# A change to a kernel

A Trainium2 kernel in raw Bass. Each change is traced through the code before it is run; then its result is given, and at the end why.

## The inputs

From the reference program:

~~~python
kernel_name = 'mk_gnn_resnorm_d1_gnn_r8_8cd8c2'
_drawn_inputs = setup_inputs
def setup_inputs(seed: int=0):
    np.random.seed(seed)
    _w = jnp.asarray
    def _rec_inputs():
        import jax
        import jax.numpy as jnp
        _gk = jax.random.key(seed)
        x = -0.000202 + 1 * jax.random.normal(jax.random.fold_in(_gk, 1), (6250, 128), jnp.float32)
        _s = jax.random.randint(jax.random.fold_in(_gk, 2), (100000,), 0, 6250, jnp.int32)
        _d = jax.random.randint(jax.random.fold_in(_gk, 3), (100000,), 0, 6250, jnp.int32)
        _loop = jnp.arange(6250, dtype=jnp.int32)
        src = jnp.concatenate([_s, _d, _loop])
        dst = jnp.concatenate([_d, _s, _loop])
        _o = jnp.argsort(dst, stable=True)
        src = src[_o]
        dst = dst[_o]
        edge_attr_128 = -6.47781e-05 + 0.999943 * jax.random.normal(jax.random.fold_in(_gk, 11), (206250, 128), jnp.float32)
        return (x, src, dst, edge_attr_128)
    x, src, dst, edge_attr_128 = _rec_inputs()
    def _L0_gnn_setup():
        import jax, jax.numpy as jnp
        import numpy as np
        N_NODES = 6250
        N_EDGES = 200000
        F = 128
        UNITS = 128
        def leaky_relu2(x):
            return jnp.where(x > 0, x, 0.2 * x)
        def glorot(key, shape):
            lim = np.sqrt(6.0 / (shape[0] + shape[1]))
            return jax.random.uniform(key, shape, jnp.float32, -lim, lim)
        key = jax.random.key(seed)
        ks = jax.random.split(key, 8)
        node = jax.random.normal(ks[0], (N_NODES, F), jnp.float32)
        edge = jax.random.normal(ks[1], (N_EDGES, F), jnp.float32)
        edge_index = jax.random.randint(ks[2], (N_EDGES, 2), 0, N_NODES, jnp.int64)
        W_lin = glorot(ks[3], (F, UNITS))
        b_lin = jnp.zeros((UNITS,), jnp.float32)
        W_att = glorot(ks[4], (2 * F, UNITS))
        b_att = jnp.zeros((UNITS,), jnp.float32)
        w_alpha = glorot(ks[5], (UNITS, 1))
        return {'node': node, 'edge': edge, 'edge_index': edge_index, 'W_lin': W_lin, 'b_lin': b_lin, 'W_att': W_att, 'b_att': b_att, 'w_alpha': w_alpha}
    _L0_gnn_all = _L0_gnn_setup()
    _L0_gnn_in = {k: v for k, v in _L0_gnn_all.items() if k in ('W_lin', 'b_lin', 'W_att', 'b_att', 'w_alpha')}
    del _L0_gnn_all
    return {'x': x, 'src': src, 'dst': dst, 'edge_attr_128': edge_attr_128, 'L0_gnn_W_lin': _L0_gnn_in['W_lin'], 'L0_gnn_b_lin': _L0_gnn_in['b_lin'], 'L0_gnn_W_att': _L0_gnn_in['W_att'], 'L0_gnn_b_att': _L0_gnn_in['b_att'], 'L0_gnn_w_alpha': _L0_gnn_in['w_alpha']}
def setup_inputs(seed=0):
    import zlib
    import numpy as np
    out = dict(_drawn_inputs(seed))
    spreads = {'L0_gnn_b_lin': (0.0, 0.1), 'L0_gnn_b_att': (0.0, 0.8)}
    factors = {}
    for name, (base, spread) in spreads.items():
        noise = np.random.default_rng([zlib.crc32(name.encode()), seed]).standard_normal(out[name].shape)
        drawn = base * np.exp(spread * noise) if base else spread * noise
        out[name] = jnp.asarray(drawn.astype(out[name].dtype))
    for name, factor in factors.items():
        out[name] = (out[name] * factor).astype(out[name].dtype)
    return out
~~~

## The kernel

This version passes the check below. Parts that the changes do not touch are left out, as marked.

~~~python
from contextlib import ExitStack
import concourse.bass as bass
from concourse import mybir
F32 = mybir.dt.float32
BF16 = mybir.dt.bfloat16
I32 = mybir.dt.int32
U16 = mybir.dt.uint16
ALU = mybir.AluOpType
ACT = mybir.ActivationFunctionType
AX_X = mybir.AxisListType.X
P = 128
BIG = float(2.0 ** 100)
LOW = float(2.0 ** 90)
EPS = 1e-5
SLOPE = 0.2
def gnn_kernel(nc, x, src, dst, w_lin, b_lin, w_att, b_att, w_alpha, out):
    N, F = x.shape
    E = src.shape[0]
    NB = -(-N // P)
    TAIL = N - (NB - 1) * P
    T = -(-E // P)
    FULL = E // T
    REST = E - FULL * T
    WIDTH = 2048
    PIECE = WIDTH // 2
    LOCAL = WIDTH.bit_length() - 1
    PHASES = LOCAL + P.bit_length() - 1
    SROWS = E // WIDTH
    SREST = E - SROWS * WIDTH
    C = 4
    CHUNK = C * P
    PER = 4
    UNIT = CHUNK // PER
    NUNITS = (E + NB * (UNIT - 1)) // UNIT
    NCH = -(-NUNITS // PER)
    SLOTS = 14
    AHEAD = 4
    U = 8
    HALF = U // 2
    R = 2 * F + 1
    BODIES = (NCH - AHEAD - 1) // U
    PAD_ROW = NB * P
    PAD_PLACES = NB * (UNIT - 1)
    PROWS = -(-PAD_PLACES // WIDTH)
    PC = PROWS * WIDTH // P
    EDGE_ROWS = SROWS + 1
    SENDER_BITS = 13
    MARK = 1 << 30
# ... lines 49 to 52 left out
    RUNS = 2 * (PHASES - LOCAL)
    def phase_of(run):
        return LOCAL + (run + 1) // 2
# ... lines 56 to 64 left out
    PAD_AT = ends_in[0]
    assert starts_in[0] == PAD_AT == 0
    table = nc.dram_tensor("qv_table", [NB * P + 1, 2 * F], F32, kind="Internal").ap()
    pads_dram = nc.dram_tensor("pads", [P, PC], F32, kind="Internal").ap()
    blocks_dram = nc.dram_tensor("unit_blocks", [1, SLOTS * P], I32, kind="Internal").ap()
    with ExitStack() as ctx:
        def sb(name, shape, dt):
            return ctx.enter_context(nc.sbuf_tensor(name, shape, dt))
        def psum(name, shape, dt):
            return ctx.enter_context(nc.psum_tensor(name, shape, dt))
        def sem(name):
            return ctx.enter_context(nc.semaphore(name))
        identf = sb("identf", [P, P], F32)
        identb = sb("identb", [P, P], BF16)
        other = sb("other", [P, P], BF16)
        part_f = sb("part_f", [P, 1], F32)
        onesf = sb("onesf", [P, P], F32)
        part_i = sb("part_i", [P, 1], I32)
        bit_i = sb("bit_i", [P, LOCAL], I32)
        sign_of = sb("sign_of", [P, PHASES - LOCAL], F32)
        past_edges = sb("past_edges", [P, 1], F32)
        tail_sign = sb("tail_sign", [P, 1], F32)
        x_sb = sb("x_sb", [P, NB, F], F32)
        w3 = sb("w3", [P, 3 * F], F32)
        bias3 = sb("bias3", [1, 3 * F], F32)
# ... lines 90 to 94 left out
        xT = sb("xT", [P, 2, P], F32)
        qv_out = sb("qv_out", [P, 2, 2 * F], F32)
        parts_mem = sb("parts_mem", [P, NB * 3 * F], BF16)
        sums = sb("sums", [P, NB, F + 1], F32)
        keys_i = sb("keys_i", [P, 2, WIDTH], I32)
        keys = keys_i[:].bitcast(F32)
        recv_mem = sb("recv_mem", [P, SLOTS * P], I32)
        recv, blocks_all = recv_mem[:, 0:T], recv_mem
        lanes = sb("lanes", [P, WIDTH], BF16)
        lane_rows = sb("lane_rows", [P, WIDTH], BF16)
        block_of, counting = lanes[:, 0:T], lane_rows[:, 0:T]
        signs = sb("signs", [P, NB + 1], F32)
        thresholds = sb("thresholds", [P, NB + 1], F32)
        block_i = sb("block_i", [P, NB + 1], I32)
        sign_sums = sb("sign_sums", [P, NB + 1], F32)
        twice = sb("twice", [P, NB], F32)
        edges_of = sb("edges_of", [P, NB], F32)
        nb_f = sb("nb_f", [P, NB], F32)
        nb_i = sb("nb_i", [P, NB], I32)
        ends = sb("ends", [P, NB], F32)
# ... lines 115 to 118 left out
        pad_up = sb("pad_up", [P, PC], F32)
        pad_turn = sb("pad_turn", [P, PC], F32)
        pad_sign = sb("pad_sign", [P, PC], F32)
        pad_block = sb("pad_block", [P, 2, PC], F32)
        unit_i = sb("unit_i", [P, SLOTS], I32)
        unit_no = sb("unit_no", [P, SLOTS], F32)
        passed = sb("passed", [P, SLOTS, NB], F32)
        blk_f = sb("blk_f", [P, SLOTS], F32)
        blk_i = sb("blk_i", [P, SLOTS], I32)
        senders = sb("senders", [P, WIDTH], I32)
        lane_bits = keys_i[:, 1 - ends_in[-1], :]
        blocks = sb("blocks", [1, SLOTS * P], I32)
        fresh = sb("fresh", [P, SLOTS * P], F32)
        peaks = sb("peaks", [P, 1 + SLOTS * P], F32)
        index = sb("index", [P, U, C], I32)
        rows = sb("rows", [P, U, C, R], F32)
        onehotT = sb("onehotT", [P, 4, CHUNK], BF16)
        leaky = sb("leaky", [P, 2, CHUNK], F32)
        unit_low = sb("unit_low", [P, PER], F32)
# ... lines 138 to 140 left out
        recip = sb("recip", [P, NB], F32)
        offset = sb("offset", [P, NB], F32)
        spare = keys.rearrange("p a w -> p (a w)")
        weightsT = spare[:, 0:2 * CHUNK].rearrange("p (s e) -> p s e", s=2)
        weights = spare[:, 2 * CHUNK:4 * CHUNK].rearrange("p (s e) -> p s e", s=2)
        sloped = spare[:, 4 * CHUNK:6 * CHUNK].rearrange("p (s e) -> p s e", s=2)
        stats = spare[:, 0:6 * NB].rearrange("p (b s) -> p b s", s=6)
        moments = spare[:, 6 * NB:8 * NB].rearrange("p (b s) -> p b s", s=2)
        turned_ps = psum("turned_ps", [P, WIDTH], F32)
        lane_rows_ps = turned_ps[:, 0:2 * CHUNK].bitcast(BF16)
        spread_ps = turned_ps[:, 0:CHUNK]
        weights_ps = turned_ps[:, CHUNK:2 * CHUNK]
        totals = turned_ps[:, 3 * CHUNK:4 * CHUNK]
        unit_sums_ps = turned_ps[:, 2 * CHUNK:4 * CHUNK].rearrange("p (i c) -> p i c", i=PER)[:, :, 0:F + 1]
        hidden_ps = psum("hidden_ps", [P, 2, CHUNK], F32)
        masked_ps = psum("masked_ps", [P, 2, CHUNK], F32)
        p_parts = parts_mem[:].rearrange("p (b s f) -> p b s f", s=3, f=F)
        elu_work = parts_mem[:].bitcast(F32)[:, 0:NB * F].rearrange("p (b f) -> p b f", f=F)
        p_f32 = sums[:, :, 0:F]
        senders_at = senders[:].rearrange("q (c p) -> q p c", p=P)
        lanes_at = lanes[:].rearrange("q (c p) -> q p c", p=P)
        filled = sem("filled")
        consts = sem("consts")
        consts_v = sem("consts_v")
# ... lines 165 to 176 left out
        run_done = sem("run_done")
# ... lines 178 to 190 left out
        pad_row_ready = sem("pad_row_ready")
        pad_stored = sem("pad_stored")
        w_cols_ready = sem("w_cols_ready")
        unpacked = sem("unpacked")
        lessened = sem("lessened")
        split = sem("split")
        indexed = sem("indexed")
        gathered = [sem(f"gathered{r}") for r in range(U)]
        lanes_ready = sem("lanes_ready")
        lane_rows_ps_done = sem("lane_rows_ps_done")
        lane_rows_ready = sem("lane_rows_ready")
        fresh_ready = sem("fresh_ready")
        spread_done = sem("spread_done")
        onehotT_ready = sem("onehotT_ready")
        hidden_done = sem("hidden_done")
        sloped_ready = sem("sloped_ready")
        leaky_ready = sem("leaky_ready")
        masked_done = sem("masked_done")
        ones_ready = sem("ones_ready")
        unit_low_ready = sem("unit_low_ready")
        new_low_ready = sem("new_low_ready")
        old_low_ready = sem("old_low_ready")
# ... lines 213 to 230 left out
        PAIRS_X = NB // 2
        assert NB % 2 == 1
        SLICES = PHASES - LOCAL
        BY = NB // SLICES
        LEAD = 2
        FILLS = 10
        assert SLICES * BY == NB
        SPLITS = [[(0, 0), (1, 0)], [(2, 0), (0, 1)], [(3, 0), (1, 1)], [(4, 0), (5, 0), (2, 1)],
                  [(6, 0), (3, 1), (4, 1)], [(5, 1), (6, 1)]]
        ALL_SPLITS = sum(len(step) for step in SPLITS)
        assert len(SPLITS) == PHASES - LOCAL - 1 and ALL_SPLITS == 2 * SLICES
        BATCHES = [(0, 3), (3, 6), (6, 7)]
        LAST_V = 3
        assert BATCHES[-1][1] * BY == NB
        def chunks(eng, step, of_half=None):
            def body(i, n):
                for j in range(n):
                    if of_half is None:
                        step(i, j)
                    else:
                        if j % HALF == 0:
                            of = of_half(i, j)
                        step(i, j, of[j % HALF * PER:(j % HALF + 1) * PER])
# ... lines 254 to 257 left out
        def blocks_of(engine, i, first, n):
            return nc.values_load_multi_w_load_instructions(
                blocks[:, bass.ds((i * U + first) * PER, n * PER)], engines=(engine,), min_val=0, max_val=NB - 1,
                skip_runtime_bounds_check_because="they are counts of blocks, clamped to NB - 1")[1]
        def place(i, j):
            return i * (U // C) + j // C, j % C * C
        def past(k, n):
            return not isinstance(k, int) or k >= n
        def real(k):
            return not isinstance(k, int) or k < NCH
        block = ctx.enter_context(nc.Block())
        @block.sync
        def _(sp):
            LAST = 96
            sp.dma_start(recv[0:LAST, :], src[0:LAST * T].rearrange("(p c) -> p c", c=T)).then_inc(edges_in, 16)
            for s, a in enumerate((src, dst)):
                sp.dma_start(keys_i[0:LAST, s, :],
                             a[0:LAST * WIDTH].rearrange("(p c) -> p c", c=WIDTH)).then_inc(edges_in, 16)
            sp.wait_ge(filled, 2)
            sp.dma_start(recv[LAST:FULL, :], src[LAST * T:FULL * T].rearrange("(p c) -> p c", c=T)).then_inc(edges_in, 16)
            sp.dma_start(recv[FULL:FULL + 1, 0:REST],
                         src[FULL * T:E].rearrange("(p c) -> p c", p=1)).then_inc(edges_in, 16)
            for s, a in enumerate((src, dst)):
                sp.dma_start(keys_i[LAST:SROWS, s, :],
                             a[LAST * WIDTH:SROWS * WIDTH].rearrange("(p c) -> p c", c=WIDTH)).then_inc(edges_in, 16)
                sp.dma_start(keys_i[SROWS:SROWS + 1, s, 0:SREST],
                             a[SROWS * WIDTH:E].rearrange("(p c) -> p c", p=1)).then_inc(edges_in, 16)
            sp.wait_ge(filled, 4)
            sp.dma_start(w3[:, 0:F], w_att[0:F, :]).then_inc(weights_in, 16)
            sp.dma_start(w3[:, F:2 * F], w_att[F:2 * F, :]).then_inc(weights_in, 16)
            sp.dma_start(w3[:, 2 * F:3 * F], w_lin).then_inc(weights_in, 16)
            sp.dma_start(bias3[0:1, 0:F], b_att.rearrange("(a d) -> a d", a=1)).then_inc(weights_in, 16)
            sp.dma_start(bias3[0:1, 2 * F:3 * F], b_lin.rearrange("(a d) -> a d", a=1)).then_inc(weights_in, 16)
            sp.dma_start(w_row[:], w_alpha.rearrange("d a -> a d")).then_inc(weights_in, 16)
            sp.dma_start(w_col[:], w_alpha).then_inc(weights_in, 16)
            sp.dma_start(x_sb[:, 0:NB - 1, :],
                         x[0:(NB - 1) * P, :].rearrange("(b p) f -> p b f", p=P)).then_inc(x_in, 16)
            sp.dma_start(x_sb[0:TAIL, NB - 1, :], x[(NB - 1) * P:N, :]).then_inc(x_in, 16)
            def store_rows(b, j):
                sp.wait_ge(qv_ready, b + 1)
                sp.dma_start(table[bass.ds(b * P, P), :], qv_out[:, j, :]).then_inc(qv_stored[j], 16)
            with sp.Fori(0, PAIRS_X) as i:
                for j in (0, 1):
                    store_rows(i * 2 + j, j)
            store_rows(NB - 1, 0)
            sp.wait_ge(pad_row_ready, 3)
            sp.dma_start(table[PAD_ROW:PAD_ROW + 1, :], pad_row[:]).then_inc(pad_stored, 16)
            sp.wait_ge(blk_ready, 1)
            sp.dma_start(blocks_dram.rearrange("a (p g) -> (a p) g", g=SLOTS), blk_i[:]).then_inc(blk_stored, 16)
            sp.wait_ge(blk_stored, 16)
            sp.dma_start(blocks[:], blocks_dram).then_inc(blk_loaded, 16)
            sp.dma_start(blocks_all[:], blocks_dram.to_broadcast([P, SLOTS * P])).then_inc(blk_loaded, 16)
            for first, end in BATCHES:
                last = min(end * BY, NB - LAST_V)
                sp.wait_ge(normed_a, last)
                sp.dma_start(out[first * BY * P:last * P, :].rearrange("(b p) f -> p b f", p=P),
                             x_sb[:, first * BY:last, :]).then_inc(stored, 16)
            sp.wait_ge(normed_v, LAST_V)
            sp.dma_start(out[(NB - LAST_V) * P:(NB - 1) * P, :].rearrange("(b p) f -> p b f", p=P),
                         x_sb[:, NB - LAST_V:NB - 1, :]).then_inc(stored, 16)
            sp.dma_start(out[(NB - 1) * P:N, :], x_sb[0:TAIL, NB - 1, :]).then_inc(stored, 16)
            sp.wait_ge(qv_stored[0], 16 * (PAIRS_X + 1))
            sp.wait_ge(qv_stored[1], 16 * PAIRS_X)
            sp.wait_ge(stored, 16 * (len(BATCHES) + 2))
        @block.gpsimd
        def _(pool):
            g = nc.gpsimd
            g.iota(block_i[:], pattern=[[1, NB + 1]], base=0, channel_multiplier=0).then_inc(consts, 1)
            g.iota(part_i[:], pattern=[[0, 1]], base=0, channel_multiplier=1).then_inc(consts, 1)
            g.iota(pad_i[:], pattern=[[1, PC]], base=0, channel_multiplier=PC).then_inc(consts, 1)
            g.iota(unit_i[:], pattern=[[1, SLOTS]], base=0, channel_multiplier=SLOTS).then_inc(consts, 1)
            pool.wait_ge(filled, 7)
            for t, one in ((identf, 1.0), (identb, 1.0), (other, 0.0)):
                g.affine_select(out=t[:], in_=t[:], compare_op=ALU.not_equal, fill=one, base=0,
                                pattern=[[-1, P]], channel_multiplier=1).then_inc(consts, 1)
            pool.wait_ge(pads_ready, 1)
            g.dma_start(pads_dram, pad_turn[:]).then_inc(pads_stored, 16)
            pool.wait_ge(pads_stored, 16)
            g.dma_start(keys[EDGE_ROWS:EDGE_ROWS + PROWS, PAD_AT, :],
                        pads_dram.rearrange("p c -> (p c)").rearrange("(q w) -> q w", w=WIDTH)).then_inc(pads_in, 16)
            pool.wait_ge(split, 1 + ALL_SPLITS)
            g.memset(sums[:], 0.0).then_inc(cleared, 1)
            pool.wait_ge(qv_stored[0], 16 * (PAIRS_X + 1))
            pool.wait_ge(qv_stored[1], 16 * PAIRS_X)
            pool.wait_ge(pad_stored, 16)
            def gather(i, j):
                k = i * U + j
                pool.wait_ge(indexed, k + 1)
                if past(k, U):
                    pool.wait_ge(chunk_sums_done, k - U + 1)
                pool.nop(nofuse=True)
                for c in range(C):
                    g.indirect_dma_start(
                        out=rows[:, j, c, 0:2 * F], out_offset=None, in_=table,
                        in_offset=bass.IndirectOffsetOnAxis(ap=index[:, j, c:c + 1], axis=0),
                    ).then_inc(gathered[j], 16)
            chunks(pool, gather)
        @block.scalar
        def _(act):
            a = nc.scalar
            act.wait_ge(prepared, 2)
            act.wait_ge(consts_v, 3)
            def count_pass(b):
                act.wait_ge(signed, b + 1)
                at = bass.ds(b + 1, 1)
                a.activation(counting, block_of, ACT.Sign, bias=thresholds[:, at],
                             accum_out=signs[:, at]).then_inc(signed, 1)
            act.wait_ge(x_in, 32)
            def stage_x(b, j):
                if past(b, 2):
                    act.wait_ge(xT_ps, b - 1)
                a.activation(x_turn[:, j, :], x_sb[:, bass.ds(b, 1), :].rearrange("p a f -> p (a f)"),
                             ACT.Copy).then_inc(x_staged, 1)
            def copy_xT(b, j):
                act.wait_ge(xT_ps, b + 1)
                a.activation(xT[:, j, :], masked_ps[:, j, 0:P], ACT.Copy).then_inc(xT_ready, 1)
            def copy_pqv(b, j, round):
                act.wait_ge(pqv_ps, b + 1)
                a.activation(p_f32[:, bass.ds(b, 1), :].rearrange("p a f -> p (a f)"),
                             hidden_ps[:, j, 0:F], ACT.Copy).then_inc(p_ready, 1)
                if past(b, 2):
                    act.wait_ge(qv_stored[j], round * 16)
                a.activation(qv_out[:, j, :], hidden_ps[:, j, F:3 * F], ACT.Copy).then_inc(qv_ready, 1)
# ... lines 381 to 403 left out
            def piece_out(run, h):
# ... lines 405 to 410 left out
                else:
# ... lines 412 to 415 left out
                    a.activation(outs[:, :, 1, :], ins[:, :, 1, :], ACT.Identity, scale=-1.0).then_inc(turn_out, 1)
            act.wait_ge(p_ready, NB)
            a.activation(p_parts[:, :, 0, :], p_f32, ACT.Copy).then_inc(split, 1)
            lessenings = 0
            for run in range(RUNS - 1):
                for h in (0, 1):
                    piece_out(run, h)
                if run % 2:
                    for s, part in SPLITS[run // 2]:
                        lessenings += 1
                        act.wait_ge(lessened, lessenings)
                        at = slice(s * BY, (s + 1) * BY)
                        a.activation(p_parts[:, at, part + 1, :], p_f32[:, at, :], ACT.Copy).then_inc(split, 1)
            def stage_index(i, j):
                k, r, rounds = i * U + j, j % U, i + j // U
                row, c = place(i, j)
                if past(k, U):
                    act.wait_ge(gathered[r], rounds * (16 * C))
                a.activation(index[:, r, :], senders_at[:, bass.ds(row, 1), c:c + C].rearrange("p a c -> p (a c)"),
                             ACT.Copy).then_inc(indexed, 1)
            def slope(k, j):
                act.wait_ge(hidden_done, k + 1)
                if past(k, 2):
                    act.wait_ge(leaky_ready, k - 1)
                a.activation(sloped[:, j % 2, :], hidden_ps[:, j % 2, :], ACT.Copy, scale=SLOPE).then_inc(sloped_ready, 1)
            def weigh(k, j):
                if past(k, 2):
                    act.wait_ge(weights_done, k - 1)
                act.wait_ge(new_low_ready, k + 1)
                for i in range(PER):
                    unit = slice(i * UNIT, (i + 1) * UNIT)
                    last = a.activation(weightsT[:, j % 2, unit], masked_ps[:, j % 2, unit], ACT.Exp,
                                        bias=peaks[:, bass.ds(k * PER + i + 1, 1)])
                last.then_inc(weightsT_ready, 1)
                act.wait_ge(growth_ready, k + 1)
                if past(k, 2):
                    act.wait_ge(sums_ready, (k - 1) * PER)
                a.activation(shrink[:, j % 2, :], growth[:, j % 2, :], ACT.Exp).then_inc(shrink_ready, 1)
            def copy_weights(k, j):
                act.wait_ge(weights_done, k + 1)
                if past(k, 2):
                    act.wait_ge(chunk_sums_done, k - 1)
                a.activation(weights[:, j % 2, :], weights_ps, ACT.Copy).then_inc(weights_ready, 1)
            act.wait_ge(unpacked, 1)
            for k in range(U):
                stage_index(0, k)
            act.wait_ge(lane_rows_ps_done, 1)
            a.activation(lane_rows[:], lane_rows_ps, ACT.Copy).then_inc(lane_rows_ready, 1)
            for k in range(4):
                if k >= 2:
                    weigh(k - 2, k - 2)
                slope(k, k)
            copy_weights(0, 0)
            stage_index(0, U)
            def step(i, j):
                k = i * U + j
                if real(k + 2):
                    weigh(k + 2, j + 2)
                if real(k + 1):
                    copy_weights(k + 1, j + 1)
                if real(k + 4):
                    slope(k + 4, j + 4)
                if real(k + U + 1):
                    stage_index(i, j + U + 1)
            chunks(act, step)
            for g in range(SLICES):
                at = slice(g * BY, (g + 1) * BY)
                act.wait_ge(divided, g + 1)
                a.activation(elu_work[:, at, :], sums[:, at, 0:F], ACT.Exp).then_inc(exp_done, 1)
            for n, (first, end) in enumerate(BATCHES):
                at = slice(first * BY, end * BY)
                act.wait_ge(spread, 3 * n + 1)
                a.activation(recip[:, at], recip[:, at], ACT.Sqrt).then_inc(sqrt_done, 1)
                act.wait_ge(spread, 3 * n + 3)
                for b in range(first * BY, min(end * BY, NB - LAST_V)):
                    a.activation(x_sb[:, b, :], x_sb[:, b, :], ACT.Identity, scale=recip[:, b:b + 1],
                                 bias=offset[:, b:b + 1]).then_inc(normed_a, 1)
        @block.tensor
        def _(pe):
            t = nc.tensor
            pe.wait_ge(consts, 7)
            pe.wait_ge(filled, FILLS)
            pe.wait_ge(weights_in, 7 * 16)
            def turn_x(b, j):
                if past(b, 2):
                    pe.wait_ge(xT_ready, b - 1)
                pe.wait_ge(x_staged, b + 1)
                t.transpose(masked_ps[:, j, 0:P], x_turn[:, j, :], identf[:]).then_inc(xT_ps, 1)
            def project(b, j):
                pe.wait_ge(xT_ready, b + 1)
                if past(b, 2):
                    pe.wait_ge(qv_ready, b - 1)
                t.matmul(hidden_ps[:, j, 0:3 * F], xT[:, j, :], w3[:], start=True, stop=False)
                t.matmul(hidden_ps[:, j, 0:3 * F], onesf[0:1, :], bias3[:], start=False, stop=True).then_inc(pqv_ps, 1)
            turn_x(0, 0)
            turn_x(1, 1)
            project(0, 0)
            def table_pairs(first, end):
                with pe.Fori(first, end) as i:
                    for j in (0, 1):
                        turn_x(i * 2 + j, j)
                        project(i * 2 + j - 1, 1 - j)
# ... lines 518 to 521 left out
            pe.wait_ge(signed, NB + 1)
            t.matmul(totals[:, 0:NB + 1], onesf[:], signs[:], start=True, stop=True).then_inc(totals_ps, 1)
            pe.wait_ge(pads_in, 16)
            for run in range(RUNS - 1):
                for h in (0, 1):
                    pe.wait_ge(run_done, 2 * run + h + 1)
                    if run:
                        pe.wait_ge(turn_out, 2 * run + h - 1)
                    for at in range(h * PIECE, (h + 1) * PIECE, P):
                        mm = t.transpose(turned_ps[:, at:at + P], keys[:, ends_in[run], at:at + P], identf[:])
                    mm.then_inc(turned, 1)
            pe.wait_ge(lanes_ready, 1)
            pe.wait_ge(run_done, 2 * RUNS)
            for at in range(0, WIDTH, P):
                mm = t.transpose(lane_rows_ps[:, at:at + P], lanes[:, at:at + P], identb[:])
            mm.then_inc(lane_rows_ps_done, 1)
            pe.wait_ge(lane_rows_ready, 1)
            def spread_lanes(i, j):
                k = i * U + j
                row, c = place(i, j)
                if past(k, 1):
                    pe.wait_ge(onehotT_ready, k)
                t.matmul(spread_ps, identb[:, bass.ds(row, 1)].to_broadcast([P, P]), lane_rows[:, c * P:c * P + CHUNK],
                         start=True, stop=True).then_inc(spread_done, 1)
            def hidden(k, j, rounds, of):
                pe.wait_ge(onehotT_ready, k + 1)
                if past(k, 2):
                    pe.wait_ge(leaky_ready, k - 1)
                pe.wait_ge(gathered[j % U], rounds * (16 * C))
                whole = hidden_ps[:, j % 2, :]
                for i in range(PER):
                    unit = slice(i * UNIT, (i + 1) * UNIT)
                    t.matmul(whole[:, unit], rows[:, j % U, i, 0:F], identf[:], is_transpose=True,
                             start=True, stop=False, skip_group_check=True)
                    for s in range(3):
                        mm = t.matmul(whole[:, unit], p_parts[:, bass.ds(of[i], 1), s, :].rearrange("p a f -> p (a f)"),
                                      onehotT[:, j % 4, unit], start=False, stop=(s == 2), skip_group_check=True)
                mm.then_inc(hidden_done, 1)
            def mask(k, j):
                pe.wait_ge(leaky_ready, k + 1)
                if past(k, 2):
                    pe.wait_ge(weightsT_ready, k - 1)
                whole = masked_ps[:, j % 2, :]
                t.matmul(whole, other[:], onehotT[:, j % 4, :], start=True, stop=False)
                t.matmul(whole, w_cols[:], leaky[:, j % 2, :], start=False, stop=True).then_inc(masked_done, 1)
            def turn_weights(k, j):
                pe.wait_ge(weightsT_ready, k + 1)
                if past(k, 1):
                    pe.wait_ge(weights_ready, k)
                for c in range(C):
                    mm = t.transpose(weights_ps[:, c * P:(c + 1) * P], weightsT[:, j % 2, c * P:(c + 1) * P], identf[:])
                mm.then_inc(weights_done, 1)
            def chunk_sums(k, j):
                pe.wait_ge(weights_ready, k + 1)
                pe.wait_ge(ones_ready, k + 1)
                if past(k, 1):
                    pe.wait_ge(sums_ready, k * PER)
                for c in range(C):
                    mm = t.matmul(unit_sums_ps[:, c, :], weights[:, j % 2, c * P:(c + 1) * P],
                                  rows[:, j % U, c, F:R], start=True, stop=True)
                mm.then_inc(chunk_sums_done, 1)
            pe.wait_ge(blk_loaded, 32)
            pe.wait_ge(split, 1 + ALL_SPLITS)
            pe.wait_ge(w_cols_ready, 1)
            early = blocks_of(mybir.EngineType.PE, 0, 0, 4)
            spread_lanes(0, 0)
            for k in range(4):
                spread_lanes(0, k + 1)
                hidden(k, k, 1, early[k * PER:(k + 1) * PER])
                if k >= 1:
                    mask(k - 1, k - 1)
            turn_weights(0, 0)
            def step(i, j, ahead):
                k = i * U + j
                if real(k + 5):
                    spread_lanes(i, j + 5)
                chunk_sums(k, j)
                if real(k + 1):
                    turn_weights(k + 1, j + 1)
                if real(k + 4):
                    hidden(k + 4, j + 4, i + 1 + (j + 4) // U, ahead)
                if real(k + 3):
                    mask(k + 3, j + 3)
            chunks(pe, step, lambda i, j: blocks_of(mybir.EngineType.PE, i, j + AHEAD, HALF))
        @block.vector
        def _(dve):
            v = nc.vector
            v.memset(recv[96:P, REST:], NB * P).then_inc(filled, 1)
            v.memset(keys_i[96:P, :, :], PAD_ROW).then_inc(filled, 1)
            v.memset(x_sb[:, NB - 1, :], 0.0).then_inc(filled, 1)
            v.memset(bias3[:], 0.0).then_inc(filled, 1)
            v.memset(identf[:], 0.0).then_inc(filled, 1)
            v.memset(identb[:], 0.0).then_inc(filled, 1)
            v.memset(other[:], -BIG).then_inc(filled, 1)
            v.memset(onesf[:], 1.0).then_inc(filled, 1)
            v.memset(pad_row[:], 0.0).then_inc(filled, 1)
            v.memset(peaks[:, 0:1], 0.5 * BIG).then_inc(filled, 1)
            dve.wait_ge(consts, 4)
            v.tensor_copy(part_f[:], part_i[:]).then_inc(consts_v, 1)
            v.tensor_copy(unit_no[:], unit_i[:]).then_inc(consts_v, 1)
            v.tensor_scalar(thresholds[:], block_i[:], -1.0, 0.5, ALU.mult, ALU.add).then_inc(consts_v, 1)
            v.memset(signs[:, 0:1], float(T)).then_inc(signed, 1)
            for j in range(PHASES - LOCAL):
                v.tensor_scalar(bit_i[:, j:j + 1], part_i[:], j, 1, ALU.arith_shift_right,
                                ALU.bitwise_and).then_inc(consts_v, 1)
            v.tensor_scalar(past_edges[:], part_i[:], float(EDGE_ROWS), -2.0, ALU.is_ge, ALU.mult).then_inc(consts_v, 1)
            dve.wait_ge(consts_v, 4 + PHASES - LOCAL)
            v.tensor_scalar(sign_of[:], bit_i[:, 0:PHASES - LOCAL], -2.0, 1.0, ALU.mult, ALU.add).then_inc(consts_v, 1)
            v.tensor_tensor(tail_sign[:], past_edges[:], bit_i[:, 0:1], ALU.mult).then_inc(consts_v, 1)
            dve.wait_ge(consts_v, 6 + PHASES - LOCAL)
            v.tensor_scalar(tail_sign[:], tail_sign[:], 1.0, None, ALU.add).then_inc(consts_v, 1)
            dve.wait_ge(edges_in, 144)
            v.tensor_scalar(recv, recv, P.bit_length() - 1, None, ALU.arith_shift_right).then_inc(prepared, 1)
            dve.wait_ge(prepared, 1)
            v.tensor_copy(block_of, recv).then_inc(prepared, 1)
            v.tensor_scalar(keys_i[:, 0, :], keys_i[:, 0, :], SENDER_BITS, MARK, ALU.logical_shift_left,
                            ALU.bitwise_or).then_inc(prepared, 1)
            dve.wait_ge(prepared, 3)
            v.tensor_tensor(keys_i[:, 0, :], keys_i[:, 0, :], keys_i[:, 1, :], ALU.bitwise_or).then_inc(prepared, 1)
            dve.wait_ge(prepared, 4)
            dve.wait_ge(consts_v, 7 + PHASES - LOCAL)
            v.tensor_scalar(keys[96:P, 0, :], keys[96:P, 0, :], tail_sign[96:P, :], None, ALU.mult).then_inc(prepared, 1)
            dve.wait_ge(prepared, 5)
            dve.wait_ge(weights_in, 7 * 16)
            dve.wait_ge(filled, FILLS)
            v.tensor_scalar(pad_row[:, 0:F], w_row[:], 0.0, -2.0 * LOW, ALU.is_gt, ALU.mult).then_inc(pad_row_ready, 1)
            dve.wait_ge(pad_row_ready, 1)
            v.tensor_scalar(pad_row[:, 0:F], pad_row[:, 0:F], LOW, None, ALU.add).then_inc(pad_row_ready, 2)
            v.tensor_scalar(w_cols[:], onesf[:], w_col[:], None, ALU.mult).then_inc(w_cols_ready, 1)
            def make_padding():
                dve.wait_ge(totals_ps, 1)
# ... lines 653 to 655 left out
                dve.wait_ge(based, 2)
                v.tensor_scalar(edges_of[:], twice[:], 0.5, None, ALU.mult).then_inc(based, 1)
                v.tensor_scalar(nb_i[:], twice[:], 0.5, float(UNIT - 1), ALU.mult, ALU.add).then_inc(based, 1)
                dve.wait_ge(based, 4)
                v.tensor_scalar(nb_i[:], nb_i[:], UNIT.bit_length() - 1, None, ALU.arith_shift_right).then_inc(based, 1)
                dve.wait_ge(based, 5)
                v.tensor_copy(nb_f[:], nb_i[:]).then_inc(based, 1)
# ... lines 663 to 688 left out
                def passes(b, i):
                    dve.wait_ge(pad_steps, b + 7)
                    v.scalar_tensor_tensor(out=pad_block[:, i, :], in0=pad_up[:], scalar=need_ends[:, bass.ds(b, 1)],
                                           in1=pad_block[:, i, :], op0=ALU.is_ge, op1=ALU.add).then_inc(pad_steps, 1)
# ... lines 693 to 704 left out
            def find_fresh():
                dve.wait_ge(blk_loaded, 32)
                v.memset(fresh[:, 0:1], 0.5 * BIG).then_inc(fresh_ready, 1)
                v.tensor_tensor(fresh[:, 1:], blocks_all[:, 1:], blocks_all[:, :SLOTS * P - 1],
                                ALU.not_equal).then_inc(fresh_ready, 1)
                dve.wait_ge(fresh_ready, 2)
                v.tensor_scalar(fresh[:, 1:], fresh[:, 1:], 1.5 * BIG, -BIG, ALU.mult, ALU.add).then_inc(fresh_ready, 1)
                dve.wait_ge(fresh_ready, 3)
            def split_p(step):
                dve.wait_ge(split, 1 + sum(len(x) for x in SPLITS[:step]))
                for s, part in SPLITS[step]:
                    at = slice(s * BY, (s + 1) * BY)
                    v.tensor_tensor(p_f32[:, at, :], p_f32[:, at, :], p_parts[:, at, part, :],
                                    ALU.subtract).then_inc(lessened, 1)
            def compare(src, dst, dist):
                ins, outs = [x.rearrange("p (m t d) -> p m t d", t=2, d=dist) for x in (src, dst)]
                a, b = ins[:, :, 0, :], ins[:, :, 1, :]
                v.tensor_tensor(outs[:, :, 0, :], a, b, ALU.min)
                return v.tensor_tensor(outs[:, :, 1, :], a, b, ALU.max)
            def compare_groups(src, dst, dist, group, r):
                ins, outs = [x.rearrange("p (g r m t d) -> p g r m t d", r=2, m=group // (2 * dist), t=2, d=dist)
                             for x in (src, dst)]
                a, b = ins[:, :, r, :, 0, :], ins[:, :, r, :, 1, :]
                v.tensor_tensor(outs[:, :, r, :, r, :], a, b, ALU.min)
                return v.tensor_tensor(outs[:, :, r, :, 1 - r, :], a, b, ALU.max)
# ... lines 730 to 768 left out
            for run in range(1, RUNS):
                phase, now = phase_of(run), starts_in[run]
                if run % 2:
# ... lines 772 to 774 left out
                    with dve.Fori(0, 2) as h:
                        side = [keys[:, n, bass.ds(h * PIECE, PIECE)] for n in (now, 1 - now)]
                        dve.wait_ge(turn_out, h + (2 * (run - 1) + 1))
                        for n in range(stages):
                            for i, r in enumerate(groups):
# ... lines 780 to 782 left out
                                last = compare(*args) if r is None else compare_groups(*args, 1 << stages, r)
                                last.then_inc(run_done if n == stages - 1 and r != 0 else compared, 1)
                    done += 2 * each
                    if run == RUNS - 1:
                        dve.wait_ge(run_done, 2 * RUNS)
                        now = (now + stages) % 2
                        for stage in range(LOCAL - 1, UNIT.bit_length() - 2, -1):
# ... lines 790 to 800 left out
            bits = keys_i[:, ends_in[-1], :]
            v.tensor_scalar(senders[:], bits, (1 << SENDER_BITS) - 1, None, ALU.bitwise_and).then_inc(unpacked, 1)
            v.tensor_scalar(lane_bits, bits, SENDER_BITS, P - 1, ALU.arith_shift_right, ALU.bitwise_and).then_inc(unpacked, 1)
            dve.wait_ge(unpacked, 2)
            v.tensor_scalar(lanes[:], senders[:], float(PAD_ROW), float(P), ALU.is_ge, ALU.mult).then_inc(unpacked, 1)
            dve.wait_ge(unpacked, 3)
            v.tensor_tensor(lanes[:], lanes[:], lane_bits, ALU.add).then_inc(lanes_ready, 1)
            dve.wait_ge(lanes_ready, 1)
            dve.wait_ge(blk_loaded, 32)
            dve.wait_ge(cleared, 1)
            def make_onehot(k, j):
                dve.wait_ge(spread_done, k + 1)
                if past(k, 4):
                    dve.wait_ge(masked_done, k - 3)
                v.tensor_scalar(onehotT[:, j % 4, :], spread_ps, part_f[:], None, ALU.is_equal).then_inc(onehotT_ready, 1)
            def leaky_relu(k, j):
                dve.wait_ge(sloped_ready, k + 1)
                if past(k, 2):
                    dve.wait_ge(masked_done, k - 1)
                v.tensor_tensor(leaky[:, j % 2, :], hidden_ps[:, j % 2, :], sloped[:, j % 2, :],
                                ALU.max).then_inc(leaky_ready, 1)
            def mark_ones(i, j):
                k = i * U + j
                row, c = place(i, j)
                if past(k, U):
                    dve.wait_ge(chunk_sums_done, k - U + 1)
                v.tensor_scalar(rows[:, j % U, :, 2 * F], lanes_at[:, bass.ds(row, 1), c:c + C].rearrange("p a c -> p (a c)"),
                                float(P), None, ALU.is_lt).then_inc(ones_ready, 1)
            def lowest(k, j):
                dve.wait_ge(masked_done, k + 1)
                if past(k, 1):
                    dve.wait_ge(new_low_ready, k)
                v.tensor_reduce(unit_low[:], masked_ps[:, j % 2, :].rearrange("p (i e) -> p i e", i=PER), AX_X,
                                ALU.max, negate=True).then_inc(unit_low_ready, 1)
            def new_peaks(k, j):
                dve.wait_ge(unit_low_ready, k + 1)
                if past(k, 1):
                    dve.wait_ge(new_low_ready, k)
                v.tensor_tensor_scan(peaks[:, bass.ds(k * PER + 1, PER)], fresh[:, bass.ds(k * PER, PER)], unit_low[:],
                                     peaks[:, bass.ds(k * PER, 1)], ALU.max, ALU.min).then_inc(new_low_ready, 1)
            def old_peaks(k, j):
                dve.wait_ge(new_low_ready, k + 1)
                if past(k, 1):
                    dve.wait_ge(growth_ready, k)
                v.tensor_tensor(old_low[:], peaks[:, bass.ds(k * PER, PER)], fresh[:, bass.ds(k * PER, PER)],
                                ALU.max).then_inc(old_low_ready, 1)
            def grow(k, j):
                dve.wait_ge(old_low_ready, k + 1)
                if past(k, 2):
                    dve.wait_ge(shrink_ready, k - 1)
                v.tensor_tensor(growth[:, j % 2, :], peaks[:, bass.ds(k * PER + 1, PER)], old_low[:],
                                ALU.subtract).then_inc(growth_ready, 1)
            def add_sums(k, j, i, of):
                dve.wait_ge(chunk_sums_done, k + 1)
                dve.wait_ge(shrink_ready, k + 1)
                if past(k, 1) or i:
                    dve.wait_ge(sums_ready, k * PER + i)
                at = sums[:, bass.ds(of[i], 1), :].rearrange("p a f -> p (a f)")
                v.scalar_tensor_tensor(out=at, in0=at, scalar=shrink[:, j % 2, i:i + 1], in1=unit_sums_ps[:, i, :],
                                       op0=ALU.mult, op1=ALU.add).then_inc(sums_ready, 1)
            make_onehot(0, 0)
            for k in range(4):
                make_onehot(k + 1, k + 1)
                if k >= 1:
                    leaky_relu(k - 1, k - 1)
                if k >= 2:
                    lowest(k - 2, k - 2)
                    new_peaks(k - 2, k - 2)
                    old_peaks(k - 2, k - 2)
                    mark_ones(0, k - 2)
                    grow(k - 2, k - 2)
            def step(i, j, of):
                k = i * U + j
                if real(k + 2):
                    lowest(k + 2, j + 2)
                    new_peaks(k + 2, j + 2)
                if real(k + 5):
                    make_onehot(k + 5, j + 5)
                if real(k + 3):
                    leaky_relu(k + 3, j + 3)
                if real(k + 2):
                    old_peaks(k + 2, j + 2)
                    mark_ones(i, j + 2)
                    grow(k + 2, j + 2)
                for n in range(PER):
                    add_sums(k, j, n, of)
            chunks(dve, step, lambda i, j: blocks_of(mybir.EngineType.DVE, i, j, HALF))
            dve.wait_ge(sums_ready, NCH * PER)
            v.tensor_scalar(recip[:], sums[:, :, F], 1e-12, None, ALU.max).then_inc(finish, 1)
            dve.wait_ge(finish, 1)
            v.reciprocal(recip[:], recip[:]).then_inc(finish, 1)
            dve.wait_ge(finish, 2)
            for g in range(SLICES):
                at = slice(g * BY, (g + 1) * BY)
                n = sums[:, at, 0:F]
                v.tensor_tensor(n, n, recip[:, at].unsqueeze(2).to_broadcast([P, BY, F]), ALU.mult).then_inc(divided, 1)
            dve.wait_ge(x_less, 1)
            for n, (first, end) in enumerate(BATCHES):
# ... lines 899 to 916 left out
                dve.wait_ge(measured, 2 * end)
                v.tensor_scalar(recip[:, at], moments[:, at, 1], EPS, None, ALU.add).then_inc(spread, 1)
                dve.wait_ge(sqrt_done, n + 1)
                v.reciprocal(recip[:, at], recip[:, at]).then_inc(spread, 1)
                dve.wait_ge(spread, 3 * n + 2)
                v.scalar_tensor_tensor(out=offset[:, at], in0=moments[:, at, 0], scalar=-1.0, in1=recip[:, at],
# ... lines 923 to 926 left out
_INS = ["x", "src", "dst", "L0_gnn_W_lin", "L0_gnn_b_lin", "L0_gnn_W_att", "L0_gnn_b_att", "L0_gnn_w_alpha"]
def kernel(**inputs):
# ... lines 929 to 934 left out
    for name in _INS:
        a = _np.ascontiguousarray(inputs[name])
        arrays[f"in_{name}"] = a
        args.append(nc.dram_tensor(f"in_{name}", a.shape, _mybir.dt.from_np(a.dtype), kind="ExternalInput").ap())
    shape = inputs["x"].shape
    args.append(nc.dram_tensor("out_0", shape, F32, kind="ExternalOutput").ap())
# ... lines 941 to 944 left out
~~~

## The check

Each version is built for the chip and then run in the instruction-level simulator with its race detector on. The run must end, and the outputs must be finite and agree with the reference within bounds. A version can fail by a data race, a semaphore race, a deadlock, NaN or inf, wrong values, a read of memory that it has not written, or a refusal by the build. The simulator fills memory that was never written with NaN and refuses most reads of bytes that still belong to an earlier tile. The race detector takes semaphore waits and drains, with what follows from them, as order. Queue order serves between TensorE's matmuls and transposes, except in the row-tile case below; on another engine it does not order a compute instruction's write after an earlier compute instruction's read, whatever the distance. It also counts as data races, when nothing orders them, two engines on one PSUM bank and 32-partition quadrant, reads included; two matmuls from different row tiles of one tiling mode into one bank and quadrant; and two Pool instructions in which different Q7 cores both read or both write the same 16 partitions, the cores being counted from each operand's start partition. A wait on an engine's compute instruction covers its earlier compute instructions. Most reads of SBUF or PSUM bytes last written under another tensor's name are refused, padding included.

## Change 1, to the kernel above

~~~diff
--- before.py
+++ after.py
@@ -77,7 +77,8 @@
         identf = sb("identf", [P, P], F32)
         identb = sb("identb", [P, P], BF16)
         other = sb("other", [P, P], BF16)
-        part_f = sb("part_f", [P, 1], F32)
+        lane_i = sb("lane_i", [P, P], I32)
+        lane = sb("lane", [P, P], BF16)
         onesf = sb("onesf", [P, P], F32)
         part_i = sb("part_i", [P, 1], I32)
         bit_i = sb("bit_i", [P, LOCAL], I32)
@@ -101,8 +102,10 @@
         recv_mem = sb("recv_mem", [P, SLOTS * P], I32)
         recv, blocks_all = recv_mem[:, 0:T], recv_mem
         lanes = sb("lanes", [P, WIDTH], BF16)
-        lane_rows = sb("lane_rows", [P, WIDTH], BF16)
-        block_of, counting = lanes[:, 0:T], lane_rows[:, 0:T]
+        onehot = sb("onehot", [P, 2, C, P], BF16)
+        senders = sb("senders", [P, WIDTH], I32)
+        counting = senders[:].bitcast(BF16)[:, 0:T]
+        block_of = lanes[:, 0:T]
         signs = sb("signs", [P, NB + 1], F32)
         thresholds = sb("thresholds", [P, NB + 1], F32)
         block_i = sb("block_i", [P, NB + 1], I32)
@@ -125,7 +128,6 @@
         passed = sb("passed", [P, SLOTS, NB], F32)
         blk_f = sb("blk_f", [P, SLOTS], F32)
         blk_i = sb("blk_i", [P, SLOTS], I32)
-        senders = sb("senders", [P, WIDTH], I32)
         lane_bits = keys_i[:, 1 - ends_in[-1], :]
         blocks = sb("blocks", [1, SLOTS * P], I32)
         fresh = sb("fresh", [P, SLOTS * P], F32)
@@ -147,8 +149,7 @@
         stats = spare[:, 0:6 * NB].rearrange("p (b s) -> p b s", s=6)
         moments = spare[:, 6 * NB:8 * NB].rearrange("p (b s) -> p b s", s=2)
         turned_ps = psum("turned_ps", [P, WIDTH], F32)
-        lane_rows_ps = turned_ps[:, 0:2 * CHUNK].bitcast(BF16)
-        spread_ps = turned_ps[:, 0:CHUNK]
+        onehotT_ps = turned_ps[:, 0:CHUNK].bitcast(BF16).rearrange("p (s c) -> p s c", s=2)
         weights_ps = turned_ps[:, CHUNK:2 * CHUNK]
         totals = turned_ps[:, 3 * CHUNK:4 * CHUNK]
         unit_sums_ps = turned_ps[:, 2 * CHUNK:4 * CHUNK].rearrange("p (i c) -> p i c", i=PER)[:, :, 0:F + 1]
@@ -197,10 +198,9 @@
         indexed = sem("indexed")
         gathered = [sem(f"gathered{r}") for r in range(U)]
         lanes_ready = sem("lanes_ready")
-        lane_rows_ps_done = sem("lane_rows_ps_done")
-        lane_rows_ready = sem("lane_rows_ready")
         fresh_ready = sem("fresh_ready")
-        spread_done = sem("spread_done")
+        onehot_ready = sem("onehot_ready")
+        onehotT_done = sem("onehotT_done")
         onehotT_ready = sem("onehotT_ready")
         hidden_done = sem("hidden_done")
         sloped_ready = sem("sloped_ready")
@@ -322,6 +322,7 @@
         @block.gpsimd
         def _(pool):
             g = nc.gpsimd
+            g.iota(lane_i[:], pattern=[[1, P]], base=0, channel_multiplier=0).then_inc(consts, 1)
             g.iota(block_i[:], pattern=[[1, NB + 1]], base=0, channel_multiplier=0).then_inc(consts, 1)
             g.iota(part_i[:], pattern=[[0, 1]], base=0, channel_multiplier=1).then_inc(consts, 1)
             g.iota(pad_i[:], pattern=[[1, PC]], base=0, channel_multiplier=PC).then_inc(consts, 1)
@@ -456,12 +457,17 @@
                 if past(k, 2):
                     act.wait_ge(chunk_sums_done, k - 1)
                 a.activation(weights[:, j % 2, :], weights_ps, ACT.Copy).then_inc(weights_ready, 1)
+            def copy_onehotT(k, j):
+                act.wait_ge(onehotT_done, k + 1)
+                if past(k, 4):
+                    act.wait_ge(masked_done, k - 3)
+                a.activation(onehotT[:, j % 4, :], onehotT_ps[:, j % 2, :], ACT.Copy).then_inc(onehotT_ready, 1)
             act.wait_ge(unpacked, 1)
             for k in range(U):
                 stage_index(0, k)
-            act.wait_ge(lane_rows_ps_done, 1)
-            a.activation(lane_rows[:], lane_rows_ps, ACT.Copy).then_inc(lane_rows_ready, 1)
+            copy_onehotT(0, 0)
             for k in range(4):
+                copy_onehotT(k + 1, k + 1)
                 if k >= 2:
                     weigh(k - 2, k - 2)
                 slope(k, k)
@@ -469,6 +475,8 @@
             stage_index(0, U)
             def step(i, j):
                 k = i * U + j
+                if real(k + 5):
+                    copy_onehotT(k + 5, j + 5)
                 if real(k + 2):
                     weigh(k + 2, j + 2)
                 if real(k + 1):
@@ -493,7 +501,7 @@
         @block.tensor
         def _(pe):
             t = nc.tensor
-            pe.wait_ge(consts, 7)
+            pe.wait_ge(consts, 8)
             pe.wait_ge(filled, FILLS)
             pe.wait_ge(weights_in, 7 * 16)
             def turn_x(b, j):
@@ -530,19 +538,13 @@
                     for at in range(h * PIECE, (h + 1) * PIECE, P):
                         mm = t.transpose(turned_ps[:, at:at + P], keys[:, ends_in[run], at:at + P], identf[:])
                     mm.then_inc(turned, 1)
-            pe.wait_ge(lanes_ready, 1)
-            pe.wait_ge(run_done, 2 * RUNS)
-            for at in range(0, WIDTH, P):
-                mm = t.transpose(lane_rows_ps[:, at:at + P], lanes[:, at:at + P], identb[:])
-            mm.then_inc(lane_rows_ps_done, 1)
-            pe.wait_ge(lane_rows_ready, 1)
-            def spread_lanes(i, j):
-                k = i * U + j
-                row, c = place(i, j)
-                if past(k, 1):
-                    pe.wait_ge(onehotT_ready, k)
-                t.matmul(spread_ps, identb[:, bass.ds(row, 1)].to_broadcast([P, P]), lane_rows[:, c * P:c * P + CHUNK],
-                         start=True, stop=True).then_inc(spread_done, 1)
+            def turn_onehot(k, j):
+                pe.wait_ge(onehot_ready, k + 1)
+                if past(k, 2):
+                    pe.wait_ge(onehotT_ready, k - 1)
+                for c in range(C):
+                    mm = t.transpose(onehotT_ps[:, j % 2, c * P:(c + 1) * P], onehot[:, j % 2, c, :], identb[:])
+                mm.then_inc(onehotT_done, 1)
             def hidden(k, j, rounds, of):
                 pe.wait_ge(onehotT_ready, k + 1)
                 if past(k, 2):
@@ -584,9 +586,9 @@
             pe.wait_ge(split, 1 + ALL_SPLITS)
             pe.wait_ge(w_cols_ready, 1)
             early = blocks_of(mybir.EngineType.PE, 0, 0, 4)
-            spread_lanes(0, 0)
+            turn_onehot(0, 0)
             for k in range(4):
-                spread_lanes(0, k + 1)
+                turn_onehot(k + 1, k + 1)
                 hidden(k, k, 1, early[k * PER:(k + 1) * PER])
                 if k >= 1:
                     mask(k - 1, k - 1)
@@ -594,7 +596,7 @@
             def step(i, j, ahead):
                 k = i * U + j
                 if real(k + 5):
-                    spread_lanes(i, j + 5)
+                    turn_onehot(k + 5, j + 5)
                 chunk_sums(k, j)
                 if real(k + 1):
                     turn_weights(k + 1, j + 1)
@@ -616,8 +618,8 @@
             v.memset(onesf[:], 1.0).then_inc(filled, 1)
             v.memset(pad_row[:], 0.0).then_inc(filled, 1)
             v.memset(peaks[:, 0:1], 0.5 * BIG).then_inc(filled, 1)
-            dve.wait_ge(consts, 4)
-            v.tensor_copy(part_f[:], part_i[:]).then_inc(consts_v, 1)
+            dve.wait_ge(consts, 5)
+            v.tensor_copy(lane[:], lane_i[:]).then_inc(consts_v, 1)
             v.tensor_copy(unit_no[:], unit_i[:]).then_inc(consts_v, 1)
             v.tensor_scalar(thresholds[:], block_i[:], -1.0, 0.5, ALU.mult, ALU.add).then_inc(consts_v, 1)
             v.memset(signs[:, 0:1], float(T)).then_inc(signed, 1)
@@ -808,11 +810,14 @@
             dve.wait_ge(lanes_ready, 1)
             dve.wait_ge(blk_loaded, 32)
             dve.wait_ge(cleared, 1)
-            def make_onehot(k, j):
-                dve.wait_ge(spread_done, k + 1)
-                if past(k, 4):
-                    dve.wait_ge(masked_done, k - 3)
-                v.tensor_scalar(onehotT[:, j % 4, :], spread_ps, part_f[:], None, ALU.is_equal).then_inc(onehotT_ready, 1)
+            def make_onehot(i, j):
+                k = i * U + j
+                row, c = place(i, j)
+                if past(k, 2):
+                    dve.wait_ge(onehotT_done, k - 1)
+                v.tensor_tensor(onehot[:, j % 2], lane[:].unsqueeze(1).to_broadcast([P, C, P]),
+                                lanes_at[:, bass.ds(row, 1), c:c + C].rearrange("p a c -> p (a c)").unsqueeze(2).to_broadcast([P, C, P]),
+                                ALU.is_equal).then_inc(onehot_ready, 1)
             def leaky_relu(k, j):
                 dve.wait_ge(sloped_ready, k + 1)
                 if past(k, 2):
@@ -860,7 +865,7 @@
                                        op0=ALU.mult, op1=ALU.add).then_inc(sums_ready, 1)
             make_onehot(0, 0)
             for k in range(4):
-                make_onehot(k + 1, k + 1)
+                make_onehot(0, k + 1)
                 if k >= 1:
                     leaky_relu(k - 1, k - 1)
                 if k >= 2:
@@ -875,7 +880,7 @@
                     lowest(k + 2, j + 2)
                     new_peaks(k + 2, j + 2)
                 if real(k + 5):
-                    make_onehot(k + 5, j + 5)
+                    make_onehot(i, j + 5)
                 if real(k + 3):
                     leaky_relu(k + 3, j + 3)
                 if real(k + 2):
~~~

### Trace

1. The hunks in order.
- SBUF: `part_f` goes; `lane_i` [128,128] int32 and `lane` [128,128] bf16 come.
- `lane_rows` goes; `onehot` [128,2,4,128] bf16 comes; `senders` moves up; `counting` becomes a bf16 view of `senders`.
- Old `senders` line removed.
- PSUM: `onehotT_ps = turned_ps[:, 0:CHUNK].bitcast(BF16)` split with s=2 replaces `lane_rows_ps` and `spread_ps`.
- Semaphores: `onehot_ready`, `onehotT_done` replace three others.
- Pool: one more iota on `consts`.
- ACT: new `copy_onehotT`, in the prologue and in `step`.
- PE: `consts` wait 7 to 8; lane transposes and `spread_lanes` replaced by `turn_onehot`.
- DVE: `consts` wait 4 to 5; `lane` copied; `make_onehot(i, j)` writes `onehot` and increments `onehot_ready`.

2. `consts` and `consts_v`. Pool now gives 5 iotas and 3 `affine_select`: 8 in all. DVE's `wait_ge(consts, 5)` covers the five iotas, since the selects stand behind `pool.wait_ge(filled, 7)` and follow them. PE's 8 is the total. The new iota writes `lane_i`, its neighbour `block_i`: different tensors. The `lane` copy takes the place of the `part_f` copy, so `consts_v` counts are unchanged. `lane` is read much later on DVE, after `dve.wait_ge(consts_v, 7 + PHASES - LOCAL)`. Values 0..127 are exact in bf16.

3. `counting` inside `senders`. T = ceil(206250/128) = 1612 bf16 columns of a 4096-column view: in range. ACT writes it in `count_pass`, serialised by `signed`. DVE's later write `v.tensor_scalar(senders[:], bits, ...)` must follow. Chain: `pe.wait_ge(signed, NB + 1)`, then the totals matmul and the sort transposes, `turned`, ACT's `piece_out`, `dve.wait_ge(turn_out, ...)`. Also `make_padding` waits on `totals_ps`. Ordered. All of `senders` is rewritten under the same name before `stage_index` reads it.

4. SBUF space. Removed 4096 + 4 bytes; added 512 + 256 + 2048 = 2816. The total shrinks.

5. Geometry of `onehotT_ps`. CHUNK = 512 fp32 columns = 2048 bytes, which is bank 0 of `turned_ps`, given a bank-aligned start; `weights_ps` is bank 1 and `unit_sums_ps` banks 2 and 3. The bf16 view has 1024 elements; s=2 gives slot 0 at bytes 0..1023 and slot 1 at bytes 1024..2047. Both slots lie in one bank. Each transpose writes 128 output partitions, all four quadrants, and the ACT copy reads all 128 partitions.

6. Legality of the new operands. The transposes are bf16 [128,128] into a bf16 PSUM view, unit step, runs of 128 starting at multiples of 256 bytes. The Trainium skill (PSUM — Partial Sum Buffer) states that transposes write the input dtype and that aligned even runs land at their own addresses. ACT reads bf16 from PSUM at element alignment. The DVE `tensor_tensor` has two SBUF inputs, both starting at partition 0, shapes [128,4,128]; the register-offset view of `lanes_at` is of the form `mark_ones` uses, with a zero-step broadcast added. No printed rule refuses it.

7. Values. `onehot[p, c', l] = (l == lanes_at[p, row, c + c'])`. Transposed, `onehotT[l, c'*128 + p]`. `index[p, r, c']` comes from `senders_at[p, row, c + c']` with the same `place`, so column c'*128 + p matches gathered row p of unit c'. Padding lanes are 128 or more and give a zero column. In the prologue `make_onehot(0, k + 1)` gives k = 1..4, `place(0, 4)` = (1, 0). Consistent.

8. Slot reuse in SBUF. `onehot[:, j % 2]` for chunk k is rewritten after `onehotT_done >= k - 1`, the transposes of chunk k-2: same slot, closed. `onehotT[:, j % 4]` for chunk k waits on `masked_done >= k - 3`, the mask of chunk k-4, which PE issues after `hidden` of that chunk: closed. U = 8 is a multiple of 4, so j % 2 and j % 4 follow k.

9. Removed PE waits: `lanes_ready`, `run_done >= 2 * RUNS`, `lane_rows_ready`. The first `turn_onehot` overwrites bank 0, last read by `piece_out`. It waits on `onehot_ready >= 1`, which DVE raises after `dve.wait_ge(lanes_ready, 1)` and after the last run's `dve.wait_ge(turn_out, ...)`. The order survives through DVE. Part of `piece_out` is left out; its `turn_out` increment is printed.

10. Bank 0 between PE and ACT. Question: can a transpose of chunk k+1 run while ACT reads chunk k? The passing code had `pe.wait_ge(onehotT_ready, k)` in `spread_lanes`; the new code has `pe.wait_ge(onehotT_ready, k - 1)` under `past(k, 2)`.
- PE `turn_onehot(0, 0)`: waits `onehot_ready >= 1`, writes slot 0, `onehotT_done` = 1.
- ACT `copy_onehotT(0, 0)`: waits `onehotT_done >= 1`, reads slot 0, bytes 0..1023.
- PE `turn_onehot(1, 1)` is next in PE's program: waits `onehot_ready >= 2`; `past(1, 2)` is false, so there is no wait on `onehotT_ready`. It writes slot 1, bytes 1024..2047.
- Does `onehot_ready >= 2` carry ACT's copy? DVE's `make_onehot(0, 1)` has k = 1, `past(1, 2)` false, no wait; it follows `make_onehot(0, 0)` directly. It knows nothing of ACT's copy 0.
- The wait that does cover copy 0 is `pe.wait_ge(onehotT_ready, k + 1)` in `hidden(0, ...)`, which stands after `turn_onehot(1, 1)`.
- In the other direction, copy 0 waits only for `onehotT_done >= 1`, not 2.
So ACT's read of slot 0 and PE's writes of slot 1 are unordered, in one bank and the same quadrants. The same skill page states that a different address in the same bank and quadrant still collides, and the check counts two engines on one bank and quadrant as a data race.

11. Later trips. Prologue k = 1: `turn_onehot(2, 2)` waits `onehotT_ready >= 1` only; copy 1 is covered first by `hidden(1)`, which comes after. `mask(k - 1)` and `hidden(0)` give no more than `onehotT_ready >= 1`. The pair (copy 1, transposes 2) is unordered too. In `step` at k = 10: `turn_onehot(15)` waits `onehotT_ready >= 14`, copy 13; `hidden(13)` in the previous step waited for the same value. Copy 14 stands first in ACT's step 9, and PE's `turn_weights(10)` in step 9 waits `weights_ready >= 10`, from ACT's step 8, and `weightsT_ready >= 11`, `weigh(10)`, also step 8. Copy 14 is not covered. `chunks` is partly left out, so the last trips are not run.

12. Deadlock in the prologue. PE: turn 0, turn 1, hidden 0 (copy 0), turn 2 (`onehot_ready >= 3` needs `onehotT_done >= 1`), hidden 1, mask 0 (leaky 0 needs slope 0). ACT: copy 0, copy 1, slope 0, copy 2, slope 1, copy 3, weigh 0. Copy 4 waits `masked_done >= 1` and turn 4, which PE issues after mask 1; mask 1 needs leaky 1 from slope 1, already issued. DVE's `make_onehot(0, 4)` needs turns up to chunk 2. No cycle appears.

13. Weighing. Counts, names, layout and space close; no cycle was found. The missing order in step 10 holds on every schedule, since no semaphore chain links copy 0 with `turn_onehot(1, 1)`, and it is met at the start of the chunk prologue. A refusal of the broadcast operand is only a remote possibility. The forecast is a data race by PSUM bank conflict on bank 0 of `turned_ps`, between ACT's `copy_onehotT(0, 0)` and PE's transposes of chunk 1.

Verdict before the run: it fails with a data race (chance of passing: 4 in 100).

### Result

The version failed with a data race.

~~~text
PsumBankConflict: PSUM bank conflict (core 0): Activation READ(turned_ps) and the earlier PE WRITE(turned_ps) both use PSUM bank 0, partitions 0-31, and nothing orders them: the earlier instruction is PE instruction #364 and engine Activation is only synchronized with PE instructions through #360.
Prior Instruction I-1922 :  PE Matmult out=[dt.bfloat16@turned_ps_set+896:[[4096, 128], [1, 128]]] in=[dt.bfloat16@identb_set:[[128, 128], [1, 128]], dt.bfloat16@onehot_set+896:[[1024, 128], [1, 128]]] start_tensor_calc=True stop_tensor_calc=True is_transpose=True tile_size=(128, 128) tile_position=(0, 0)  update:S[onehotT_done]++1
Current Instruction I-755 : ACT Activation wait:S[onehotT_done]>=1 out=[dt.bfloat16@onehotT_set:[[2048, 128], [1, 512]]] in=[dt.bfloat16@turned_ps_set:[[4096, 128], [1, 512]], 0, 1, 0] func=ActivationFunctionType.Copy  update:S[onehotT_ready]++1
~~~

## Trying a fix

Step 10 found this. PE #364, offset +896 of `turned_ps`, is the last transpose of chunk 1, and Activation knows PE only through #360, chunk 0. Step 11's later pairs share it. `turn_onehot` must wait for the previous chunk's copy, because both slots fill bank 0.

~~~diff
--- before.py
+++ after.py
@@ -541,6 +541,6 @@
             def turn_onehot(k, j):
                 pe.wait_ge(onehot_ready, k + 1)
-                if past(k, 2):
-                    pe.wait_ge(onehotT_ready, k - 1)
+                if past(k, 1):
+                    pe.wait_ge(onehotT_ready, k)
                 for c in range(C):
                     mm = t.transpose(onehotT_ps[:, j % 2, c * P:(c + 1) * P], onehot[:, j % 2, c, :], identb[:])
~~~

Chunk k's transposes now follow copy k-1, and copy k follows them through `onehotT_done`, so PE and ACT alternate on bank 0. The new risk is a cycle: `turn_onehot(k + 5)` needs copy k+4, which is first in ACT's step k-1 and needs only PE work of step k-1 or earlier; in the prologue, copy 3 precedes `weigh(0)`. None appears. A second race hidden by the first, or something in left-out lines, remains possible, but a pass is likely. Chance of passing: 88 in 100.

The patched version passed the check.

The pass confirms that the added wait orders every use of bank 0 in this run and that no cycle or second fault was behind it; the patched version was not run on a chip. The patch cures the fault. It gives up the overlap of chunk k's transposes with ACT's copy of chunk k-1, so the second PSUM slot buys no concurrency. The rest of the change stays.

## Why change 1 failed

The deciding rule, stated in the Trainium skill (PSUM — Partial Sum Buffer) and applied by the check: two engines on one bank and quadrant collide even at disjoint columns. Before the change, `pe.wait_ge(onehotT_ready, k)` in `spread_lanes` held each write to bank 0 behind DVE's read of the previous chunk.

On a chip, an overlap in time raises `PSUM_COLLISION` and the reader mostly gets wrong data (not run).

The trace in hindsight. Step 10 decided it, on step 5's byte count. Step 5 assumed a bank-aligned start, which the message confirms with bank 0. Steps 3 and 9 rested partly on left-out lines of `make_padding` and `piece_out`, and step 11 on `chunks`. The patched version leaves the broadcast `tensor_tensor`, `counting` in `senders` and the removed PE waits unchanged, and it passes, which settles these doubts for the check only. The later unordered pairs of step 11 are the same fault, not reached in the failing run; the new wait orders them too. One reason in step 11 is false: `mask(0)` waits for `leaky_ready >= 1`, which follows `slope(0)` and so also copy 1, which ACT issues before it. The pair stays unordered because `mask(0)` stands after `turn_onehot(2, 2)` in PE's program.

To carry over. When a change double-buffers a PSUM tile between TensorE and a reading engine, add up the slots in bytes against the 2 KiB bank. If both slots share a bank and quadrant, and the read of a chunk does not wait for the next chunk's write, the writer must wait for the read of the previous chunk, not just the chunk two back.
